# A change to a kernel

A Trainium2 kernel in Tile for eight cores. Each change is traced through the code before it is run; then its result is given, and at the end why.

## The inputs

From the reference program:

~~~python
kernel_name = 'mk_adaln_d1_jaxref_r8_597daf'
~~~

The reference program's inputs, by name, type and shape, before any split over the cores:

~~~text
L0_attn_x: bfloat16 [4, 512, 128]
L0_attn_emb_weight: bfloat16 [32, 16]
L0_attn_qkv_w: bfloat16 [3072, 128]
L0_attn_o_w: bfloat16 [128, 1024]
L0_ffn_router_w: bfloat16 [160, 128]
L0_ffn_expert_bias: bfloat16 [160]
L0_ffn_w_gate: bfloat16 [160, 64, 128]
L0_ffn_w_down: bfloat16 [160, 128, 64]
L0_ffn_w_gate_shared: bfloat16 [64, 128]
L0_ffn_w_down_shared: bfloat16 [128, 64]
L0_c: bfloat16 [4, 128]
L0_wmod: bfloat16 [128, 768]
~~~

## The kernel

This version passes the check below.

~~~python
import numpy as np
import ml_dtypes
from concourse import mybir
import concourse.bass as bass
BF = mybir.dt.bfloat16
F32 = mybir.dt.float32
I32 = mybir.dt.int32
AF = mybir.ActivationFunctionType
OP = mybir.AluOpType
AX = mybir.AxisListType
OKSUM = 128 * 32 + 16 * 512
LOWS = [0, 1, 2, 3, 4, 5, 6, 7, 8, 12, 16, 23, 32, 46, 64, 91]
def input_shard_spec():
    return {
        "L0_attn_x": (("core_a", "core_b"), None, None),
        "L0_c": (("core_a", "core_b"), None),
    }
def _bucket(rel):
    a = abs(rel)
    b = max(k for k in range(16) if LOWS[k] <= a)
    return b + (16 if rel > 0 else 0)
def _bias_select():
    d = np.zeros((2, 32, 512), np.float32)
    for half, s in ((0, 1), (1, -1)):
        far = 31 if s > 0 else 15
        for n in range(511):
            d[half, _bucket(s * (255 - n)), n] += 1.0
            d[half, far, n] -= 1.0
    return d
def kernel(tc, ins, outs):
    nc = tc.nc
    bf16 = ml_dtypes.bfloat16
    eye = np.eye(128, dtype=np.float32)
    c_sel = nc.inline_tensor(_bias_select().astype(bf16), name="c_sel")
    c_perm = nc.inline_tensor(np.stack([np.concatenate([eye[::-1], eye], 1), np.concatenate([eye, eye[::-1]], 1)]).astype(bf16), name="c_perm")
    c_eye = nc.inline_tensor(eye.astype(bf16), name="c_eye")
    c_selx = nc.inline_tensor(np.repeat(eye[0:32, 0:32], 64, axis=1).astype(bf16), name="c_selx")
    c_eye32 = nc.inline_tensor(eye, name="c_eye32")
    x = ins["L0_attn_x"]
    cv = ins["L0_c"]
    wmod = ins["L0_wmod"]
    qkv = ins["L0_attn_qkv_w"]
    o_w = ins["L0_attn_o_w"]
    emb = ins["L0_attn_emb_weight"]
    rw = ins["L0_ffn_router_w"]
    eb = ins["L0_ffn_expert_bias"]
    wg = ins["L0_ffn_w_gate"].rearrange("e i h -> (e i) h")
    wd = ins["L0_ffn_w_down"]
    wgs = ins["L0_ffn_w_gate_shared"]
    wds = ins["L0_ffn_w_down_shared"]
    b_dram = nc.dram_tensor("b_scr", [16, 512], F32)
    e_dram = nc.dram_tensor("e_scr", [16, 512], BF)
    c_dram = [nc.dram_tensor(f"c_scr{t}", [128, 128], BF) for t in range(2)]
    from contextlib import ExitStack
    ET = mybir.EngineType
    with ExitStack() as st:
        cst = st.enter_context(tc.sbuf_pool(name="cst", bufs=1))
        wrk = st.enter_context(tc.sbuf_pool(name="wrk", bufs=3))
        prg = st.enter_context(tc.sbuf_pool(name="prg", bufs=6))
        srg = st.enter_context(tc.sbuf_pool(name="srg", bufs=20))
        big = st.enter_context(tc.psum_pool(name="big", bufs=2))
        st.enter_context(tc.manual_schedule(engines={ET.PE, ET.Activation, ET.DVE, ET.Pool, ET.SP}))
        st_a = ExitStack()
        epl = st_a.enter_context(tc.sbuf_pool(name="epl", bufs=1))
        pp = st.enter_context(tc.psum_pool(name="pp", bufs=1))
        wup = cst.tile([128, 512], BF, name="wup")
        nc.vector.memset(wup[:], 0.0)
        pe_half = nc.tensor.snap(nc.tensor.partition_id() % 2)
        xt = cst.tile([128, 4, 128], BF, name="xt")
        nc.sync.dma_start(out=xt[:], in_=x[0].rearrange("(a p) d -> p a d", p=128))
        cT = cst.tile([128, 1], BF, name="cT")
        nc.scalar.dma_start(out=cT[:], in_=cv.rearrange("o d -> d o"))
        nc.scalar.preload_act_table_set("natural_log_exp_and_others")
        sel = cst.tile([32, 2, 512], BF, name="sel")
        nc.gpsimd.dma_start(out=sel[:], in_=c_sel.rearrange("o p f -> p o f"))
        em = cst.tile([32, 16], BF, name="em")
        nc.gpsimd.dma_start(out=em[:], in_=emb[:, :])
        p_half = nc.gpsimd.snap(nc.gpsimd.partition_id() % 2)
        perm = cst.tile([128, 256], BF, name="perm")
        nc.gpsimd.dma_start(out=perm[:], in_=c_perm[bass.ds(p_half, 1), :, :].rearrange("o p f -> p (o f)"))
        wm = cst.tile([128, 768], BF, name="wm")
        nc.sync.dma_start(out=wm[:], in_=wmod[:, :])
        wq = cst.tile([128, 3072], BF, name="wq")
        for j in range(3):
            nc.sync.dma_start_transpose(out=wq[:, 1024 * j:1024 * j + 1024].unsqueeze(1), in_=qkv[1024 * j:1024 * j + 1024, :])
        wgT = cst.tile([128, 10240], BF, name="wgT")
        wdD = cst.tile([128, 20480], BF, name="wdD")
        owT = cst.tile([128, 8, 128], BF, name="owT")
        rwT = cst.tile([128, 160], BF, name="rwT")
        wgsT = cst.tile([128, 64], BF, name="wgsT")
        xres = cst.tile([128, 2, 128], BF, name="xres")
        def fuse_wd(eng, k):
            o = 1 if k >= 8 else 0
            blk = wdD[64:128, 2048 * k:2048 * k + 2048].rearrange("p (k r) -> p k r", r=256)
            eng.tensor_copy(blk[:, :, o:o + 128], blk[:, :, o + 127:o + 255])
        def wd_ap(p):
            c = 256 * p + (1 if p >= 64 else 0)
            return wdD[:, c:c + 128]
        def warm(pool, tag, n):
            wps = pool.tile([128, 512], F32, name="wps", tag=tag)
            for _ in range(n):
                nc.tensor.matmul(wps[:], lhsT=wup[:, 0:128], rhs=wup[:], start=True, stop=True)
        one_k = cst.tile([1, 128], BF, name="one_k")
        one_c = cst.tile([128, 1], F32, name="one_c")
        madd = cst.tile([128, 4], F32, name="madd")
        V = cst.tile([128, 4, 16, 65], BF, name="V")
        nc.vector.memset(one_k[:], 1.0)
        eps = cst.tile([128, 1], F32, name="eps")
        nc.vector.memset(eps[:], 1e-5)
        nhalf = cst.tile([128, 4], F32, name="nhalf")
        nc.vector.memset(nhalf[:], -0.5)
        nc.vector.memset(one_c[:], 1.0)
        nc.vector.memset(madd[:], 0.0)
        nc.vector.memset(madd[:, 1::2], 1.0)
        nc.vector.memset(V[:, :, :, 64:65], 1.0)
        cex = cst.tile([128, 1], F32, name="cex")
        crec = cst.tile([128, 1], F32, name="crec")
        sc32 = cst.tile([128, 1], F32, name="sc32")
        schl = cst.tile([128, 2], BF, name="schl")
        schl_b = cst.tile([128, 2, 128], BF, name="schl_b")
        modg = cst.tile([128, 2, 128], F32, name="modg")
        gsgn = cst.tile([128, 2, 128], F32, name="gsgn")
        gate = cst.tile([128, 2, 128], F32, name="gate")
        modc = cst.tile([128, 4], F32, name="modc")
        st1 = cst.tile([128, 4, 6], F32, name="st1")
        mv1 = cst.tile([128, 4, 2], F32, name="mv1")
        rs1 = cst.tile([128, 4], F32, name="rs1")
        xn = cst.tile([128, 4, 128], BF, name="xn")
        hT = cst.tile([128, 512], BF, name="hT")
        hTq = cst.tile([128, 256], BF, name="hTq")
        warm(big, "big", 3)
        e_ps = pp.tile([16, 512], F32, name="e_ps", tag="a")
        nc.tensor.matmul(e_ps[:], lhsT=em[:], rhs=sel[:, bass.ds(pe_half, 1), :].rearrange("p o f -> p (o f)"), start=True, stop=True)
        warm(big, "big", 1)
        e_sb = cst.tile([16, 512], BF, name="e_sb")
        nc.scalar.activation(cex[:], cT[:], AF.Exp, scale=-1.0)
        for a in range(4):
            nc.vector.bn_stats(st1[:, a, :], xt[:, a, :])
        for a in range(4):
            nc.vector.bn_aggr(mv1[:, a, :], st1[:, a, :])
        nc.vector.tensor_scalar(cex[:], cex[:], 1.0, None, OP.add)
        nc.vector.reciprocal(crec[:], cex[:])
        nc.vector.tensor_mul(sc32[:], cT[:], crec[:])
        nc.vector.tensor_copy(schl[:, 0:1], sc32[:])
        nc.vector.tensor_sub(schl[:, 1:2], sc32[:], schl[:, 0:1])
        nc.scalar.activation(rs1[:], mv1[:, :, 1], AF.Ln, bias=eps[:])
        nc.scalar.activation(rs1[:], rs1[:], AF.Exp, scale=-0.5)
        nc.scalar.activation(e_sb[:], e_ps[:], AF.Exp)
        nc.gpsimd.dma_start(out=e_dram[:, :], in_=e_sb[:])
        nc.gpsimd.tensor_scalar(schl_b[:], schl[:].unsqueeze(2).to_broadcast([128, 2, 128]), 2.0, None, OP.mult)
        modc_ps = pp.tile([128, 4], F32, name="modc_ps", tag="k")
        for n, j in enumerate((0, 1, 3, 4)):
            for z in range(2):
                nc.tensor.matmul(modc_ps[:, n:n + 1], lhsT=wm[:, 128 * j:128 * j + 128], rhs=schl[:, z:z + 1], start=(z == 0), stop=(z == 1))
        warm(big, "big", 1)
        wps = big.tile([128, 512], F32, name="wps", tag="big")
        nc.tensor.matmul(wps[:, 0:256], lhsT=wup[:, 0:128], rhs=wup[:, 0:256], start=True, stop=True)
        nmr = cst.tile([128, 1], F32, name="nmr")
        nc.vector.tensor_scalar(nmr[:], mv1[:, 3, 0:1], rs1[:, 3:4], -1.0, OP.mult, OP.mult)
        for a in range(3):
            nc.vector.tensor_scalar(xn[:, a, :], xt[:, a, :], mv1[:, a, 0:1], rs1[:, a:a + 1], OP.subtract, OP.mult)
        nc.scalar.activation(xn[:, 3, :], xt[:, 3, :], AF.Identity, scale=rs1[:, 3:4], bias=nmr[:])
        nc.vector.tensor_add(modc[:], modc_ps[:], madd[:])
        hq_ps = pp.tile([128, 256], F32, name="hq_ps", tag="q")
        h_ps = [pp.tile([128, 256], F32, name=f"h_ps{z}", tag="va"[z]) for z in range(2)]
        for a in range(4):
            xa = xn[:, bass.ds(pe_half * (3 - 2 * a) + a, 1), :].rearrange("p o d -> p (o d)")
            if a < 2:
                nc.tensor.matmul(hq_ps[:, 128 * a:128 * a + 128], lhsT=xa, rhs=perm[:, 128:256], start=True, stop=True)
            nc.tensor.matmul(h_ps[a // 2][:, 128 * (a % 2):128 * (a % 2) + 128], lhsT=xa, rhs=perm[:, 0:128], start=True, stop=True)
        warm(big, "big", 1)
        nc.scalar.activation(hTq[:], hq_ps[:], AF.Identity, scale=modc[:, 1:2], bias=modc[:, 0:1])
        for z in range(2):
            nc.vector.tensor_scalar(hT[:, 256 * z:256 * z + 256], h_ps[z][:], modc[:, 1:2], modc[:, 0:1], OP.mult, OP.add)
        idn = cst.tile([128, 128], BF, name="idn")
        nc.sync.dma_start(out=idn[:], in_=c_eye[:, :])
        idn32 = cst.tile([128, 128], F32, name="idn32")
        nc.sync.dma_start(out=idn32[:], in_=c_eye32[:, :])
        ebias = cst.tile([1, 160], BF, name="ebias")
        nc.sync.dma_start(out=ebias[:], in_=eb[:].unsqueeze(0))
        wds_n = cst.tile([128, 64], BF, name="wds_n")
        nc.sync.dma_start(out=wds_n[:], in_=wds[:, :])
        selx = cst.tile([32, 32, 64], BF, name="selx")
        nc.sync.dma_start(out=selx[:].rearrange("p e i -> p (e i)"), in_=c_selx[:, :])
        s_half = nc.sync.snap(nc.sync.partition_id() % 2)
        E = epl.tile([128, 16, 384], BF, name="E")
        base = e_dram[:, :]
        for g in range(4):
            src = bass.AP(base.tensor, 4 * g * 512, [[1, 128], [512, 4], [1, 384]])
            nc.sync.dma_start(out=E[:, 4 * g:4 * g + 4, :], in_=src)
        nc.sync.dma_start_transpose(out=owT[:], in_=o_w[:, :])
        nc.sync.dma_start_transpose(out=rwT[:].unsqueeze(1), in_=rw[:, :])
        nc.sync.dma_start_transpose(out=wgsT[:].unsqueeze(1), in_=wgs[:, :])
        for t in range(2):
            nc.sync.dma_start(out=xres[:, t, :], in_=x[0, bass.ds(s_half * (384 - 256 * t) + 128 * t, 128), :])
        for q in range(4):
            nc.sync.dma_start_transpose(out=wgT[:, 2560 * q:2560 * q + 2560].unsqueeze(1), in_=wg[2560 * q:2560 * q + 2560, :])
        wd_flat = wd[:, :, :]
        def load_wd(q):
            r0 = 4096 * q - (q == 4)
            nc.sync.dma_start_transpose(
                out=wdD[:, 4096 * q:4096 * q + 4096].unsqueeze(1),
                in_=bass.AP(wd_flat.tensor, 64 * r0, [[64, 4096], [1, 128]]))
        for q in range(4):
            load_wd(q)
        QT = cst.tile([128, 8, 256], BF, name="QT")
        KT = cst.tile([128, 8, 512], BF, name="KT")
        aT = cst.tile([128, 8, 2, 128], BF, name="aT")
        rec = cst.tile([128, 8, 2, 2, 1], F32, name="rec")
        Pt, Av, As, Tp, Sp = {}, {}, {}, {}, {}
        ORD = [(1, 0, 2, 3), (2, 1, 0, 3)]
        def evac(eng, out, in_):
            if eng is nc.scalar:
                nc.scalar.activation(out, in_, AF.Copy)
            else:
                eng.tensor_copy(out, in_)
        def proj_q(p, eng=nc.vector):
            q_ps = pp.tile([128, 256], F32, name="q_ps", tag="v" if p == 1 else "q")
            nc.tensor.matmul(q_ps[:], lhsT=wq[:, 128 * p:128 * p + 128], rhs=hTq[:], start=True, stop=True)
            evac(eng, QT[:, p, :], q_ps[:])
        def proj_k(p):
            k_ps = pp.tile([128, 512], F32, name="k_ps", tag="k")
            nc.tensor.matmul(k_ps[:], lhsT=wq[:, 1024 + 128 * p:1024 + 128 * p + 128], rhs=hT[:], start=True, stop=True)
            nc.vector.tensor_copy(KT[:, p, :], k_ps[:])
        def proj_v(a, g, eng, tag="v"):
            v_ps = pp.tile([128, 8, 64], F32, name="v_ps", tag=tag)
            nc.tensor.matmul(v_ps[:], lhsT=hT[:, 128 * a:128 * a + 128], rhs=wq[:, 2048 + 512 * g:2048 + 512 * g + 512], start=True, stop=True)
            pend.append((eng, V[:, a, 8 * g:8 * g + 8, 0:64], v_ps[:]))
        pend = []
        def evac_v():
            while pend:
                evac(*pend.pop(0))
        def scores(i, slots=range(4)):
            t, p = divmod(i, 8)
            if i not in Sp:
                Sp[i] = big.tile([128, 2, 4, 128], F32, name="s_ps", tag="big")
                Pt[i] = prg.tile([128, 2, 4, 128], BF, name="P", tag="p2")
            for s_ in slots:
                ka = ORD[t][s_]
                for h in range(2):
                    nc.tensor.matmul(
                        Sp[i][:, h, s_, :],
                        lhsT=KT[64 * h:64 * h + 64, p, 128 * ka:128 * ka + 128],
                        rhs=QT[64 * h:64 * h + 64, p, 128 * t:128 * t + 128], start=True, stop=True)
        def expo(i, a=0, b=4):
            nc.scalar.activation(Pt[i][:, :, a:b, :], Sp[i][:, :, a:b, :], AF.Exp, scale=0.125)
        def emul(i):
            t, p = divmod(i, 8)
            P = Pt[i]
            Eb = E[:, 2 * p:2 * p + 2, :].rearrange("p h (s q) -> p h s q", q=128)
            if i < 5:
                nc.gpsimd.tensor_mul(P[:, :, 0:2, :], P[:, :, 0:2, :], Eb[:, :, 0:2, :])
            elif t == 0:
                nc.gpsimd.tensor_mul(P[:, :, 0, :], P[:, :, 0, :], Eb[:, :, 0, :])
            else:
                nc.gpsimd.tensor_mul(P[:, :, 0, :], P[:, :, 0, :], Eb[:, :, 0, :])
        def emul_v(i):
            t, p = divmod(i, 8)
            P = Pt[i]
            Eb = E[:, 2 * p:2 * p + 2, :].rearrange("p h (s q) -> p h s q", q=128)
            b = 3 if t else 2
            nc.vector.tensor_mul(P[:, :, 1:b, :], P[:, :, 1:b, :], Eb[:, :, 1:b, :])
        def av_mm(i):
            t, p = divmod(i, 8)
            P = Pt[i]
            avb = pp.tile([128, 512], F32, name="av", tag="v" if i >= 8 and i % 2 else "a")
            av = avb[:, 0:130].rearrange("p (h d) -> p h d", h=2)
            Av[i] = av
            if i >= 5:
                nc.tensor.matmul(avb[:, 256:512], lhsT=wup[:, 0:128], rhs=wup[:, 0:256], start=True, stop=True)
            for h in range(2):
                for n, s_ in enumerate((3, 2, 1, 0)):
                    nc.tensor.matmul(av[:, h, :], lhsT=P[:, h, s_, :], rhs=V[:, ORD[t][s_], 2 * p + h, :], start=(n == 0), stop=(n == 3))
        def norm(i):
            t, p = divmod(i, 8)
            av = Av[i]
            nc.vector.reciprocal(rec[:, p, t], av[:, :, 64:65])
            As[i] = wrk.tile([128, 2, 64], BF, name="a_sb")
            nc.vector.tensor_mul(As[i][:], av[:, :, 0:64], rec[:, p, t].to_broadcast([128, 2, 64]))
        def transp_mm(i, a_sb):
            t_ps = pp.tile([128, 128], F32, name="t_ps", tag="q")
            nc.tensor.matmul(t_ps[:], lhsT=a_sb[:].rearrange("p h d -> p (h d)"), rhs=perm[:, 128:256], start=True, stop=True)
            Tp[i] = t_ps
        def transp_evac(i, eng):
            t, p = divmod(i, 8)
            evac(eng, aT[:, p, t, :], Tp[i][:])
        rga = cst.tile([128, 128], F32, name="rga")
        xdg = cst.tile([128, 2, 128], F32, name="xdg")
        rw32 = cst.tile([128, 160], F32, name="rw32")
        wdsT = cst.tile([64, 128], BF, name="wdsT")
        cntE = cst.tile([16, 1], F32, name="cntE")
        ejk = cst.tile([16, 512], BF, name="ejk")
        lok = cst.tile([128, 32], F32, name="lok")
        cnt = cst.tile([128, 1], F32, name="cnt")
        okf = cst.tile([1, 1], I32, name="okf")
        att, xps, lgp, cbp, acc, Su, Ct = {}, {}, {}, {}, {}, {}, {}
        def gates():
            modg_ps = pp.tile([128, 2, 128], F32, name="modg_ps", tag="a")
            for n, j in enumerate((2, 5)):
                for z in range(2):
                    nc.tensor.matmul(modg_ps[:, n, :], lhsT=schl_b[:, z, :], rhs=wm[:, 128 * j:128 * j + 128], start=(z == 0), stop=(z == 1))
            nc.scalar.activation(modg[:], modg_ps[:], AF.Copy)
        def gate_ops(k, z):
            if z == 0:
                nc.gpsimd.tensor_scalar(gsgn[:, k, :], modg[:, k, :], 0.0, -0.5, OP.is_ge, OP.add)
            if z == 1:
                nc.gpsimd.tensor_mul(gate[:, k, :], modg[:, k, :], gsgn[:, k, :])
            if z == 2:
                nc.gpsimd.tensor_scalar(gate[:, k, :], gate[:, k, :], 0.25, 2.0, OP.max, OP.mult)
            if z == 3:
                if k == 0:
                    nc.scalar.activation(rga[:], gate[:, 0, :], AF.Ln, scale=0.25)
                    nc.scalar.activation(rga[:], rga[:], AF.Exp, scale=-1.0)
                nc.gpsimd.tensor_mul(gate[:, k, :], gate[:, k, :], gsgn[:, k, :])
        def aside(i):
            if i in (1, 2, 3, 4):
                gate_ops(0, i - 1)
            if i == 5:
                nc.gpsimd.tensor_mul(rga[:], rga[:], gsgn[:, 0, :])
            if i == 9:
                nc.gpsimd.tensor_mul(xdg[:], xres[:], rga[:].unsqueeze(1).to_broadcast([128, 2, 128]))
            if i == 8:
                nc.gpsimd.tensor_copy(rw32[:], rwT[:])
            if i == 8:
                ds_ps = pp.tile([64, 128], BF, name="ds_ps", tag="k")
                nc.tensor.transpose(ds_ps[:], wds_n[:], idn[:])
                nc.vector.tensor_copy(wdsT[:], ds_ps[:])
        x1 = cst.tile([128, 2, 128], F32, name="x1")
        st2 = cst.tile([128, 2, 6], F32, name="st2")
        mv2 = cst.tile([128, 2, 2], F32, name="mv2")
        rs2 = cst.tile([128, 2], F32, name="rs2")
        xn2 = cst.tile([128, 2, 128], F32, name="xn2")
        hhi = cst.tile([128, 2, 128], BF, name="hhi")
        hfu = cst.tile([128, 2, 128], F32, name="hfu")
        prb = cst.tile([128, 2, 160], F32, name="prb")
        prz = cst.tile([128, 2, 160], F32, name="prz")
        msk = prz
        mx8 = cst.tile([128, 2, 8], F32, name="mx8")
        sm = cst.tile([128, 2], F32, name="sm")
        rsm = cst.tile([128, 2], F32, name="rsm")
        cmb = cst.tile([128, 2, 160], BF, name="cmb")
        cbT = cst.tile([128, 2, 128], BF, name="cbT")
        cb0 = cst.tile([32, 2, 128], BF, name="cb0")
        ssh = cst.tile([64, 2, 128], BF, name="ssh")
        xsh = cst.tile([128, 2, 128], F32, name="xsh")
        yt = hfu
        NS = 16
        def ptile(shape, dt, name):
            return pp.tile(shape, dt, name=name, tag="k")
        def oproj(t, ps):
            if t not in att:
                att[t] = ptile([128, 128], F32, f"att{t}")
            for p in ps:
                nc.tensor.matmul(att[t][:], lhsT=aT[:, p, t, :], rhs=owT[:, p, :], start=(p == 0), stop=False)
            if 7 in ps:
                nc.tensor.matmul(att[t][:], lhsT=idn32[:], rhs=xdg[:, t, :], start=False, stop=True)
        def x1_stage(t):
            nc.vector.tensor_mul(x1[:, t, :], att[t][:], gate[:, 0, :])
            nc.vector.bn_stats(st2[:, t, :], x1[:, t, :])
            nc.vector.bn_aggr(mv2[:, t, :], st2[:, t, :])
        def rstd(t, eng):
            r = rs2[:, t:t + 1]
            if eng is nc.scalar:
                nc.scalar.activation(r, mv2[:, t, 1:2], AF.Ln, bias=eps[:])
                nc.scalar.activation(r, r, AF.Exp, scale=-0.5)
            else:
                nc.gpsimd.tensor_scalar(r, mv2[:, t, 1:2], 1e-5, None, OP.add)
                nc.gpsimd.tensor_tensor(r, r, nhalf[:, 0:1], OP.pow)
        def xn_stage(t):
            nc.vector.tensor_scalar(xn2[:, t, :], x1[:, t, :], mv2[:, t, 0:1], rs2[:, t:t + 1], OP.subtract, OP.mult)
        def x2_mm(t):
            xps[t] = ptile([128, 128], F32, f"x2_ps{t}")
            nc.tensor.transpose(xps[t][:], xn2[:, t, :], idn32[:])
        def x2_evac(t):
            nc.vector.tensor_scalar(hfu[:, t, :], xps[t][:], modc[:, 3:4], modc[:, 2:3], OP.mult, OP.add)
            nc.vector.tensor_copy(hhi[:, t, :], hfu[:, t, :])
        def lg_mm(t):
            lgp[t] = ptile([128, 160], F32, f"lg_ps{t}")
            nc.tensor.matmul(lgp[t][:], lhsT=one_k[:], rhs=ebias[:], start=True, stop=False)
            nc.tensor.matmul(lgp[t][:], lhsT=hfu[:, t, :], rhs=rw32[:], start=False, stop=True)
        def lg_post(t):
            nc.vector.max(mx8[:, t, :], lgp[t][:])
            nc.vector.match_replace(prz[:, t, :], mx8[:, t, :], lgp[t][:], -3.0e38)
        def mask(t):
            nc.gpsimd.tensor_scalar(msk[:, t, :], prz[:, t, :], -2.9e38, None, OP.is_le)
        def probs(t):
            nc.scalar.activation(prb[:, t, :], lgp[t][:], AF.Tanh, scale=0.5)
        def cmb_vec(t):
            nc.vector.scalar_tensor_tensor(cmb[:, t, :], prb[:, t, :], 1.0, msk[:, t, :], OP.add, OP.mult, accum_out=sm[:, t:t + 1])
        def cmb_mm(t):
            cbp[t] = ptile([128, 2, 128], BF, f"cb_ps{t}")
            nc.tensor.transpose(cbp[t][:, 0, :], cmb[:, t, 2 * NS:160], idn[:])
            nc.tensor.transpose(cbp[t][0:32, 1, :], cmb[:, t, 0:2 * NS], idn[:])
        def cb_evac(t):
            nc.vector.tensor_copy(cbT[:, t, :], cbp[t][:, 0, :])
            nc.gpsimd.dma_start(out=bass.AP(c_dram[t][:, :].tensor, 0, [[128, 64], [8192, 2], [1, 128]]), in_=cbT[:, t, :])
            nc.vector.tensor_copy(cb0[:, t, :], cbp[t][0:32, 1, :])
        def fetch(t, c):
            C = crg.tile([128, 16, 128], BF, name="C", tag="c4")
            Ct[t, c] = C
            for par in range(2):
                src = bass.AP(c_dram[t][:, :].tensor, par * 8192 + (c - 1) * 2048, [[0, 64], [128, 16], [1, 128]])
                nc.sync.dma_start(out=C[64 * par:64 * par + 64, :, :], in_=src)
        Ups = {}
        def silu(t, g):
            nc.scalar.activation(Su[t, g][:], Ups[t, g][:], AF.Silu)
        def up(t, g, act=True):
            Su[t, g] = srg.tile([128, 8, 128], BF, name="S", tag="s2")
            u_ps = big.tile([128, 8, 128], F32, name="u_ps", tag="big")
            Ups[t, g] = u_ps
            for j in range(8):
                p = 8 * g + j
                nc.tensor.matmul(u_ps[:, j, :], lhsT=wgT[:, 128 * p:128 * p + 128], rhs=hhi[:, t, :], start=True, stop=True)
            if act:
                silu(t, g)
        def weigh(t, g):
            S = Su[t, g]
            if 8 * g < NS:
                for z in range(2):
                    cs_ps = pp.tile([128, 4, 128], F32, name="cs_ps", tag="qv"[z])
                    for j in range(4):
                        p = 8 * g + 4 * z + j
                        nc.tensor.matmul(cs_ps[:, j, :], lhsT=selx[:, 2 * p:2 * p + 2, :], rhs=cb0[:, t, :], start=True, stop=True)
                    nc.vector.tensor_mul(S[:, 4 * z:4 * z + 4, :], S[:, 4 * z:4 * z + 4, :], cs_ps[:])
            else:
                o = 8 * (g % 2)
                nc.vector.tensor_mul(S[:], S[:], Ct[t, g // 2][:, o:o + 8, :])
        def down(t, g):
            if g == 0:
                acc[t] = pp.tile([128, 128], F32, name=f"acc{t}", tag="ak"[t])
            for j in range(8):
                p = 8 * g + j
                nc.tensor.matmul(acc[t][:], lhsT=Su[t, g][:, j, :], rhs=wd_ap(p), start=(p == 0), stop=(p == 79))
        sps = {}
        def shared_up():
            sh_ps = ptile([64, 2, 128], F32, "sh_ps")
            nc.tensor.matmul(sh_ps[:], lhsT=wgsT[:], rhs=hhi[:], start=True, stop=True)
            nc.scalar.activation(ssh[:], sh_ps[:], AF.Silu)
        def shared_down():
            sps[0] = ptile([128, 2, 128], F32, "os_ps")
            for t in range(2):
                nc.tensor.matmul(sps[0][:, t, :], lhsT=ssh[:, t, :], rhs=wdsT[:], start=True, stop=True)
        def shared_add():
            nc.vector.tensor_mul(xsh[:], sps[0][:], gate[:, 1:2, :].to_broadcast([128, 2, 128]))
            nc.gpsimd.tensor_add(xsh[:], xsh[:], x1[:])
            nc.vector.tensor_scalar(rsm[:], sm[:], 2e-9, 0.4, OP.add, OP.mult)
            nc.vector.reciprocal(rsm[:], rsm[:])
        def finish(t, yout):
            nc.vector.scalar_tensor_tensor(yt[:, t, :], acc[t][:], rsm[:, t:t + 1], gate[:, 1, :], OP.mult, OP.mult)
            nc.vector.tensor_add(yout[:, t, :], yt[:, t, :], xsh[:, t, :])
        def range_check(k):
            if k == 0:
                nc.vector.tensor_scalar(ejk[:], e_sb[:], 1e-10, None, OP.is_ge)
                nc.vector.scalar_tensor_tensor(ejk[:], e_sb[:], 1e10, ejk[:], OP.is_le, OP.mult, accum_out=cntE[:])
                recf = rec[:].rearrange("p a b c o -> p (a b c o)")
                nc.vector.tensor_scalar(lok[:], recf, 1e-30, None, OP.is_ge)
                nc.vector.scalar_tensor_tensor(lok[:], recf, 1e20, lok[:], OP.is_le, OP.mult, accum_out=cnt[:])
            else:
                ok_ps = ptile([1, 1], F32, "ok_ps")
                nc.tensor.matmul(ok_ps[:], lhsT=cnt[:], rhs=one_c[:], start=True, stop=False)
                nc.tensor.matmul(ok_ps[:], lhsT=cntE[:], rhs=one_c[0:16, :], start=False, stop=True)
                nc.vector.tensor_copy(okf[:], ok_ps[:])
        proj_q(0, nc.scalar)
        for z in range(2):
            k_ps = pp.tile([128, 256], F32, name="k_ps", tag="ka"[z])
            nc.tensor.matmul(k_ps[:], lhsT=wq[:, 1024:1152], rhs=hT[:, 256 * z:256 * z + 256], start=True, stop=True)
            nc.vector.tensor_copy(KT[:, 0, 256 * z:256 * z + 256], k_ps[:])
        proj_q(1)
        scores(0)
        expo(0)
        proj_k(1)
        proj_v(0, 0, nc.scalar, "a")
        proj_v(1, 0, nc.scalar)
        evac_v()
        emul(0)
        for i in range(16):
            if i > 0:
                expo(i)
            evac_v()
            if 4 <= i:
                transp_evac(i - 4, nc.vector)
            if i < 6:
                proj_k(i + 2)
                proj_q(i + 2)
            if i + 1 < 16:
                scores(i + 1)
            if i >= 6:
                emul_v(i - 1)
            if i == 13:
                xn_stage(0)
            if i == 11:
                oproj(0, [7])
            if i == 0:
                gates()
            if i >= 2:
                av_mm(i - 2)
                norm(i - 2)
            if i >= 3:
                transp_mm(i - 3, As[i - 3])
            if i < 6:
                proj_v((2, 3, 0, 1, 2, 3)[i], (0, 0, 1, 1, 1, 1)[i], nc.vector if i == 0 else nc.scalar)
            if i > 0:
                emul(i)
            aside(i)
            if i == 10:
                oproj(0, range(7))
            if i == 11:
                x1_stage(0)
            if i == 12:
                rstd(0, nc.scalar)
            if i == 13:
                x2_mm(0)
            if i == 14:
                x2_evac(0)
            if i == 15:
                lg_mm(0)
        A, B = 0, 1
        nc.scalar.preload_act_table_set("silu_and_others")
        emul_v(15)
        transp_evac(12, nc.vector)
        lg_post(0)
        mask(0)
        up(A, 0, False)
        probs(0)
        silu(A, 0)
        av_mm(14)
        norm(14)
        transp_mm(13, As[13])
        transp_evac(13, nc.vector)
        av_mm(15)
        norm(15)
        transp_mm(14, As[14])
        cmb_vec(0)
        transp_evac(14, nc.vector)
        up(A, 1)
        transp_mm(15, As[15])
        cmb_mm(0)
        transp_evac(15, nc.vector)
        cb_evac(0)
        oproj(1, range(8))
        x1_stage(1)
        rstd(1, nc.gpsimd)
        st_a.close()
        crg = st.enter_context(tc.sbuf_pool(name="crg", bufs=6, reuse_waits="tile"))
        y = cst.tile([128, 2, 128], BF, name="y")
        y2 = cst.tile([128, 2, 128], BF, name="y2")
        fuse_wd(nc.gpsimd, 0)
        fuse_wd(nc.gpsimd, 1)
        for z in range(4):
            gate_ops(1, z)
        for k in range(2, 8):
            fuse_wd(nc.gpsimd, k)
        load_wd(4)
        for c in range(1, 5):
            fetch(A, c)
        up(A, 2)
        weigh(A, 0)
        xn_stage(1)
        up(A, 3)
        down(A, 0)
        x2_mm(1)
        x2_evac(1)
        up(A, 4)
        weigh(A, 1)
        lg_mm(1)
        lg_post(1)
        up(A, 5)
        mask(1)
        probs(1)
        down(A, 1)
        up(A, 6)
        cmb_vec(1)
        up(A, 7)
        cmb_mm(1)
        cb_evac(1)
        for c in range(1, 5):
            fetch(B, c)
        shared_up()
        up(A, 8)
        shared_down()
        range_check(0)
        up(A, 9)
        shared_add()
        range_check(1)
        for k in range(8, 10):
            fuse_wd(nc.gpsimd, k)
        downs = [(A, 2), (A, 3), (B, 0), (B, 1), (A, 4), (A, 5), (A, 6), (A, 7), (B, 2), (B, 3), (A, 8), (A, 9), (B, 4), (B, 5), (B, 6), (B, 7), (B, 8), (B, 9)]
        for n in range(len(downs) + 1):
            if n < 10:
                up(B, n)
            if n < len(downs):
                weigh(*downs[n])
            if n >= 1:
                down(*downs[n - 1])
                if downs[n - 1][1] == 9:
                    finish(downs[n - 1][0], y)
        okv = nc.values_load(okf[0:1, 0:1], min_val=0, max_val=16384)
        with tc.If(okv < OKSUM):
            eb_ps = ptile([16, 512], F32, "eb_ps")
            nc.tensor.matmul(eb_ps[:], lhsT=em[:], rhs=sel[:, bass.ds(pe_half, 1), :].rearrange("p o f -> p (o f)"), start=True, stop=True)
            eb_sb = prg.tile([16, 512], F32, name="eb_sb", tag="p2")
            nc.vector.tensor_copy(eb_sb[:, 0:512], eb_ps[:])
            nc.sync.dma_start(out=b_dram[:, :], in_=eb_sb[:, 0:512])
            bbase = b_dram[:, :]
            for p in range(8):
                a_sb = [wrk.tile([128, 2, 64], BF, name="a_sb") for _ in range(2)]
                for h in range(2):
                    B = prg.tile([128, 512], F32, name="B", tag="p2")
                    nc.sync.dma_start(out=B[:, 0:384], in_=bass.AP(bbase.tensor, (2 * p + h) * 512, [[1, 128], [1, 384]]))
                    for qt in range(2):
                        f_ps = pp.tile([128, 512], F32, name="f_ps", tag="v")
                        nc.tensor.matmul(f_ps[:], lhsT=QT[64 * h:64 * h + 64, p, 128 * qt:128 * qt + 128], rhs=KT[64 * h:64 * h + 64, p, :], start=True, stop=True)
                        sf = prg.tile([128, 512], F32, name="sf", tag="p2")
                        nc.vector.tensor_scalar(sf[:, 0:512], f_ps[:], 0.125, None, OP.mult)
                        for a in range(2 + qt):
                            o = 128 * (1 - a + qt)
                            nc.vector.tensor_add(sf[:, 128 * a:128 * a + 128], sf[:, 128 * a:128 * a + 128], B[:, o:o + 128])
                        mxr = wrk.tile([128, 1], F32, name="mxr")
                        nc.vector.reduce_max(mxr[:], sf[:, 0:512], axis=AX.X)
                        nc.vector.tensor_scalar(mxr[:], mxr[:], -1.0, None, OP.mult)
                        lsum = wrk.tile([128, 1], F32, name="lsum")
                        pf = prg.tile([128, 1024], BF, name="pf", tag="p2")
                        nc.scalar.activation(pf[:, 0:512], sf[:, 0:512], AF.Exp, bias=mxr[:], accum_out=lsum[:])
                        nc.vector.reciprocal(lsum[:], lsum[:])
                        tp_ps = ptile([128, 512], BF, "tp_ps")
                        for a in range(4):
                            nc.tensor.transpose(tp_ps[:, 128 * a:128 * a + 128], pf[:, 128 * a:128 * a + 128], idn[:])
                        nc.vector.tensor_copy(pf[:, 512:1024], tp_ps[:])
                        fo_ps = pp.tile([128, 64], F32, name="fo_ps", tag="a")
                        for a in range(4):
                            nc.tensor.matmul(fo_ps[:], lhsT=pf[:, 512 + 128 * a:640 + 128 * a], rhs=V[:, a, 2 * p + h, 0:64], start=(a == 0), stop=(a == 3))
                        nc.vector.tensor_scalar(a_sb[qt][:, h, :], fo_ps[:], lsum[:], None, OP.mult)
                for qt in range(2):
                    transp_mm(8 * qt + p, a_sb[qt])
                    transp_evac(8 * qt + p, nc.vector)
            att.clear()
            for t in range(2):
                oproj(t, range(8))
                x1_stage(t)
                rstd(t, nc.gpsimd)
                xn_stage(t)
                x2_mm(t)
                x2_evac(t)
                lg_mm(t)
                lg_post(t)
                mask(t)
                probs(t)
                cmb_vec(t)
                cmb_mm(t)
                cb_evac(t)
            shared_up()
            shared_down()
            shared_add()
            for t in range(2):
                for g in range(10):
                    if g % 2 == 0 and 8 * g >= NS:
                        fetch(t, g // 2)
                    up(t, g)
                    weigh(t, g)
                    down(t, g)
            for t in range(2):
                finish(t, y2)
            nc.gpsimd.tensor_copy(y[:], y2[:])
        every = cst.tile([128, 8, 256], BF, name="every")
        with tc.collective(replica_groups=[list(range(8))], shared_outs=[every[:]], sems=1) as cc:
            (recv,) = cc.sems
            cc.remote_dma_broadcast_einops(every[:], y[:].rearrange("p t d -> p (t d)"), remote_sem=recv, repeat="R p f -> S p R f")
            cc.wait_inc(recv, 16, acquire=[every[:]])
        for t in range(2):
            for k, eng in enumerate((nc.sync, nc.scalar)):
                dst = bass.AP(outs[0][:, :, :].tensor, 128 * (128 * t + k * (384 - 256 * t)), [[128, 128], [512 * 128, 4], [1, 128]])
                eng.dma_start(out=dst, in_=every[:, k::2, 128 * t:128 * t + 128])
~~~

## The check

Each version is built for the chip and then run in the instruction-level simulator with its race detector on. The run must end, and the outputs must be finite and agree with the reference within bounds. A version can fail by a data race, a semaphore race, a deadlock, NaN or inf, wrong values, a read of memory that it has not written, or a refusal by the build. The simulator fills memory that was never written with NaN and refuses most reads of bytes that still belong to an earlier tile. Tile gives a tile its slot at its first write; tiles of one tag take their slots in the order in which the code first writes them, while other ready work may be reordered; a deadlock over slots is found when the kernel is built.

## Change 1, to the kernel above

~~~diff
--- before.py
+++ after.py
@@ -308,18 +308,20 @@
             if z == 2:
                 nc.gpsimd.tensor_scalar(gate[:, k, :], gate[:, k, :], 0.25, 2.0, OP.max, OP.mult)
             if z == 3:
-                if k == 0:
-                    nc.scalar.activation(rga[:], gate[:, 0, :], AF.Ln, scale=0.25)
-                    nc.scalar.activation(rga[:], rga[:], AF.Exp, scale=-1.0)
                 nc.gpsimd.tensor_mul(gate[:, k, :], gate[:, k, :], gsgn[:, k, :])
         def aside(i):
-            if i in (1, 2, 3, 4):
+            if i in (1, 2, 3):
                 gate_ops(0, i - 1)
-            if i == 5:
+            if i == 6:
+                nc.scalar.activation(rga[:], gate[:, 0, :], AF.Ln, scale=0.25)
+                nc.scalar.activation(rga[:], rga[:], AF.Exp, scale=-1.0)
+            if i == 7:
+                gate_ops(0, 3)
+            if i == 8:
                 nc.gpsimd.tensor_mul(rga[:], rga[:], gsgn[:, 0, :])
             if i == 9:
                 nc.gpsimd.tensor_mul(xdg[:], xres[:], rga[:].unsqueeze(1).to_broadcast([128, 2, 128]))
-            if i == 8:
+            if i == 10:
                 nc.gpsimd.tensor_copy(rw32[:], rwT[:])
             if i == 8:
                 ds_ps = pp.tile([64, 128], BF, name="ds_ps", tag="k")
@@ -382,7 +384,7 @@
             nc.vector.max(mx8[:, t, :], lgp[t][:])
             nc.vector.match_replace(prz[:, t, :], mx8[:, t, :], lgp[t][:], -3.0e38)
         def mask(t):
-            nc.gpsimd.tensor_scalar(msk[:, t, :], prz[:, t, :], -2.9e38, None, OP.is_le)
+            nc.vector.tensor_scalar(msk[:, t, :], prz[:, t, :], -2.9e38, None, OP.is_le)
         def probs(t):
             nc.scalar.activation(prb[:, t, :], lgp[t][:], AF.Tanh, scale=0.5)
         def cmb_vec(t):
@@ -484,17 +486,25 @@
                 proj_q(i + 2)
             if i + 1 < 16:
                 scores(i + 1)
+            if i == 13:
+                x2_mm(0)
             if i >= 6:
                 emul_v(i - 1)
-            if i == 13:
-                xn_stage(0)
+            if i == 14:
+                lg_mm(0)
             if i == 11:
                 oproj(0, [7])
+                x1_stage(0)
             if i == 0:
                 gates()
             if i >= 2:
                 av_mm(i - 2)
                 norm(i - 2)
+            if i == 13:
+                x2_evac(0)
+            if i == 14:
+                lg_post(0)
+                mask(0)
             if i >= 3:
                 transp_mm(i - 3, As[i - 3])
             if i < 6:
@@ -504,90 +514,87 @@
             aside(i)
             if i == 10:
                 oproj(0, range(7))
-            if i == 11:
-                x1_stage(0)
             if i == 12:
                 rstd(0, nc.scalar)
-            if i == 13:
-                x2_mm(0)
-            if i == 14:
-                x2_evac(0)
-            if i == 15:
-                lg_mm(0)
+                xn_stage(0)
         A, B = 0, 1
         nc.scalar.preload_act_table_set("silu_and_others")
-        emul_v(15)
-        transp_evac(12, nc.vector)
-        lg_post(0)
-        mask(0)
         up(A, 0, False)
         probs(0)
         silu(A, 0)
+        transp_evac(12, nc.vector)
         av_mm(14)
+        emul_v(15)
         norm(14)
         transp_mm(13, As[13])
         transp_evac(13, nc.vector)
         av_mm(15)
         norm(15)
         transp_mm(14, As[14])
+        transp_evac(14, nc.vector)
         cmb_vec(0)
-        transp_evac(14, nc.vector)
         up(A, 1)
         transp_mm(15, As[15])
+        transp_evac(15, nc.vector)
         cmb_mm(0)
-        transp_evac(15, nc.vector)
         cb_evac(0)
         oproj(1, range(8))
         x1_stage(1)
-        rstd(1, nc.gpsimd)
         st_a.close()
         crg = st.enter_context(tc.sbuf_pool(name="crg", bufs=6, reuse_waits="tile"))
         y = cst.tile([128, 2, 128], BF, name="y")
         y2 = cst.tile([128, 2, 128], BF, name="y2")
+        rstd(1, nc.gpsimd)
         fuse_wd(nc.gpsimd, 0)
         fuse_wd(nc.gpsimd, 1)
-        for z in range(4):
-            gate_ops(1, z)
-        for k in range(2, 8):
-            fuse_wd(nc.gpsimd, k)
-        load_wd(4)
         for c in range(1, 5):
             fetch(A, c)
+        load_wd(4)
         up(A, 2)
         weigh(A, 0)
         xn_stage(1)
         up(A, 3)
-        down(A, 0)
         x2_mm(1)
         x2_evac(1)
-        up(A, 4)
+        down(A, 0)
         weigh(A, 1)
         lg_mm(1)
         lg_post(1)
-        up(A, 5)
         mask(1)
+        up(A, 4)
         probs(1)
+        cmb_vec(1)
         down(A, 1)
-        up(A, 6)
-        cmb_vec(1)
-        up(A, 7)
         cmb_mm(1)
         cb_evac(1)
+        for k in range(2, 5):
+            fuse_wd(nc.gpsimd, k)
+        for z in range(4):
+            gate_ops(1, z)
+        for k in range(5, 8):
+            fuse_wd(nc.gpsimd, k)
         for c in range(1, 5):
             fetch(B, c)
+        up(A, 5)
+        up(A, 6)
         shared_up()
-        up(A, 8)
+        up(A, 7)
         shared_down()
         range_check(0)
+        up(A, 8)
         up(A, 9)
+        for k in range(8, 10):
+            fuse_wd(nc.gpsimd, k)
+        up(B, 0)
+        weigh(A, 2)
+        up(B, 1)
         shared_add()
         range_check(1)
-        for k in range(8, 10):
-            fuse_wd(nc.gpsimd, k)
-        downs = [(A, 2), (A, 3), (B, 0), (B, 1), (A, 4), (A, 5), (A, 6), (A, 7), (B, 2), (B, 3), (A, 8), (A, 9), (B, 4), (B, 5), (B, 6), (B, 7), (B, 8), (B, 9)]
+        down(A, 2)
+        downs = [(A, 3), (B, 0), (B, 1), (A, 4), (A, 5), (A, 6), (A, 7), (A, 8), (A, 9), (B, 2), (B, 3), (B, 4), (B, 5), (B, 6), (B, 7), (B, 8), (B, 9)]
         for n in range(len(downs) + 1):
-            if n < 10:
-                up(B, n)
+            if n + 2 < 10:
+                up(B, n + 2)
             if n < len(downs):
                 weigh(*downs[n])
             if n >= 1:
~~~

### Trace

1. The diff, hunk by hunk.
 - `gate_ops`/`aside`: the `rga` Ln/Exp pair moves to i=6, the sign multiply (z=3) to i=7, `rga*gsgn` to i=8, and `rw32` to i=10.
 - `mask`: Pool becomes DVE, on `msk` (alias of `prz`).
 - Loop body: `x1_stage(0)` stays at i=11, but right after `oproj(0,[7])`. `xn_stage(0)` moves to i=12; `x2_mm(0)` stays at i=13 but earlier in the trip, and `x2_evac(0)` moves to i=13. `lg_mm(0)`, `lg_post(0)` and `mask(0)` move to i=14. PSUM tag "k" is used.
 - Tail: `emul_v(15)` comes after `av_mm(14)`, evacuations move, and `rstd(1)` follows `st_a.close()`.
 - FFN: fetches precede `load_wd(4)`; `fuse_wd`, `gate_ops(1,·)`, the ups and `shared_*` are reordered; `up(B,0)`, `up(B,1)`, `weigh(A,2)` and `down(A,2)` leave the loop; `downs` loses (A,2) and the loop issues `up(B, n + 2)`.

2. Does `rga` still see an unsigned gate? At i=1,2,3, `gate_ops(0,0..2)` builds gsgn, |gate|/2 and max/mult. The Ln at i=6 reads `gate[:, 0, :]`, which is positive. The sign multiply is at i=7, a write after that read in trace order. Then `rga*gsgn` at i=8 and `xdg` at i=9. The only later reader of the signed gate 0 is `x1_stage(0)` at i=11. Values are unchanged.

3. `rw32` is written by Pool at i=10 and first read by `lg_mm(0)` at i=14. `rwT` was loaded long before. Closed.

4. Is `mask` legal on DVE? It is an in-place fp32 `tensor_scalar` with `is_le` on SBUF, with input and output at identical addresses and start partition 0. The Trainium skill's VectorE page warns about partial overlap in the two-port mode; here port 1 reads and writes the same half. It follows `match_replace` on DVE, a same-engine read after write which that page says needs a semaphore; Tile's tracker sees `prz` written then read and orders it. Legal.

5. Tag "k" (one slot) through the loop: ds_ps at i=8, att0 at i=10, x2_ps0 at i=13, lg_ps0 at i=14.
 - i=11, PE: scores(12), `oproj(0,[7])`, av_mm(9). aT[7] comes from `transp_evac(7)` (i-4=7) at the top of the trip. DVE: transp_evac(7), emul_v(10), x1_stage(0), norm(9). x1_stage waits for `oproj(0,[7])`, which waits on DVE only for the earlier evacuation. No cycle.
 - i=12, Act: expo(12), then rstd(0), needing mv2 from i=11. DVE: norm(10), then xn_stage(0), which waits on that rstd. expo(12) needs scores(12) from i=11. No cycle.
 - i=13, PE: scores(14), x2_mm(0), av_mm(11). x2_mm waits on xn_stage(0) from i=12, and att0 was freed by x1_stage. DVE: emul_v(12), norm(11), x2_evac(0); both PE products precede in PE order.
 - i=14, PE: scores(15), lg_mm(0), av_mm(12). hfu was written at i=13. DVE: norm(12), lg_post(0), mask(0).
 Every wait points backwards in trace order.

6. Tail. `up(A,0)` needs hhi[:,0], written at i=13, and a big slot: Sp[14], freed by expo(14). `probs(0)` runs after expo(15) and the set preload; lg_ps0 is freed by lg_post and probs before `cmb_mm(0)` takes "k". Does `av_mm(15)` read P[15] before E is applied? `emul_v(15)` is traced after av_mm(14) and before av_mm(15), and DVE reaches it after transp_evac(12), whose matmul was at i=15. Tag q alternates: transp_mm(13) after evac(12), 14 after evac(13), 15 after evac(14). The wrk pool has three slots: As[14] reuses As[11], whose reader ran at i=14. As[15] reuses As[12], read at i=15. Closed.

7. E is released at `st_a.close()`; its last readers, `emul(15)` and `emul_v(15)`, are traced before it. The crg tiles overlay that space with `reuse_waits="tile"`, and the first writers are the SP fetches. `rstd(1)` touches only rs2, mv2 and nhalf, so crossing the close matters nothing.

8. SP queue: fetch(A,1..4), load_wd(4), fetch(B,1..4). Does any Pool wait close a loop? fetch(A) waits on the c_dram[0] DMA, issued by Pool before `rstd(1)`. fetch(B) waits on the c_dram[1] DMA, issued by Pool after fuse 0 and 1, which need only load_wd(0). fuse 8 waits on load_wd(4), ahead of fetch(B). crg has six slots: A takes four, B1 and B2 two. B3 waits for weigh(A,3) to free C(A,1); B4 waits for weigh(A,5). Those weighs need A fetches only, and the first B consumer, weigh(B,2), stands after (A,9). No cycle.

9. Is each wdD block fused before use? fuse k covers p=8k..8k+7, exactly what down(·,k) reads. fuse 0,1 precede down(A,0); fuse 2..7 come after down(A,1) and before down(A,2); fuse 8,9 precede the loop, with load_wd(4) before them. Closed.

10. FFN "k" order: att1, x2_ps1, lg_ps1, cb_ps1, sh_ps, os_ps, ok_ps, acc1. PE: up(A,2), cs(A,0), up(A,3), x2_mm(1), down(A,0), cs(A,1), lg_mm(1), up(A,4), down(A,1), cmb_mm(1). DVE: weigh(A,0), xn_stage(1), x2_evac(1), weigh(A,1), lg_post, mask, cmb_vec, cb_evac. cmb_vec(1) needs probs(1), behind silu(A,4), which needs up(A,4); that precedes down(A,1). os_ps is read in shared_add, before ok_ps; acc1 opens at down(B,0), after the okf copy. acc0 takes "a" after norm(14).

11. `gate[:,1]` is finished by Pool (z=0..3) before shared_add reads it; modg came from i=0. hhi[:,1] is written by x2_evac(1), before shared_up and up(B,0).

12. The loop has 17 downs. n=0: up(B,2), weigh(A,3). n=1: up(B,3), weigh(B,0), down(A,3). n=7: up(B,9), weigh(A,8). n=9: down(A,9), finish(A). n=17: down(B,9), finish(B). With A0, A1, A2 outside, each (t,g) is weighed and summed once; p=0 starts and p=79 stops in order. srg has 20 slots for 20 S tiles. No index is missing.

13. Weighing: the riskiest new access is `x2_mm(0)` ahead of av_mm(11) on PE, closed by `xn_stage(0)` standing in trip 12 after `rstd(0)`. No fault emerged, so a pass is expected, with residual doubt on slot and DMA ordering inside the builder.

Verdict before the run: it passes the check (chance of passing: 89 in 100).

### Result

The version passed the check.

## Why change 1 passed

A near version deadlocked:

~~~text
concourse.bass_interp.DeadlockException: Deadlock detected!
Tile ok_ps_1329 (needed by I-1330, InstMatmult from kernel.py::462) is waiting for a slot of tag 'k' of pool 'pp' (bufs=1); all of that tag's slots are held by acc1_1211.
If the tiles on a line above must be live at the same time, raise bufs= for their tag or give some of them another tag.
Core 0, ins I-1331, InstMatmult from kernel.py::463 deadlocked waiting for instruction I-1330, InstMatmult from kernel.py::462 to start in instruction I-1331
Core 0, ins I-1332, InstTensorCopy from kernel.py::464 deadlocked waiting for instruction I-1331, InstMatmult from kernel.py::463 to complete in instruction I-1332
[cut]
~~~

From that version to this one:

~~~diff
--- before.py
+++ after.py
@@ -568,5 +568,9 @@
         cmb_mm(1)
         cb_evac(1)
-        for k in range(2, 8):
+        for k in range(2, 5):
+            fuse_wd(nc.gpsimd, k)
+        for z in range(4):
+            gate_ops(1, z)
+        for k in range(5, 8):
             fuse_wd(nc.gpsimd, k)
         for c in range(1, 5):
@@ -577,7 +581,6 @@
         up(A, 7)
         shared_down()
+        range_check(0)
         up(A, 8)
-        for z in range(4):
-            gate_ops(1, z)
         up(A, 9)
         for k in range(8, 10):
@@ -586,4 +589,6 @@
         weigh(A, 2)
         up(B, 1)
+        shared_add()
+        range_check(1)
         down(A, 2)
         downs = [(A, 3), (B, 0), (B, 1), (A, 4), (A, 5), (A, 6), (A, 7), (A, 8), (A, 9), (B, 2), (B, 3), (B, 4), (B, 5), (B, 6), (B, 7), (B, 8), (B, 9)]
@@ -593,10 +598,4 @@
             if n < len(downs):
                 weigh(*downs[n])
-            if n == 5:
-                shared_add()
-            if n == 6:
-                range_check(0)
-            if n == 8:
-                range_check(1)
             if n >= 1:
                 down(*downs[n - 1])
~~~

Tag `"k"` of pool `pp` has one slot, and `acc1` takes it: `tag="ak"[t]` with t=1 gives `"k"`. It opens at `down(B, 0)`, loop trip n=2, and its last reader is `finish(B, ...)` at n=17. No other `"k"` tile can be written in between.

Here `shared_add()` and `range_check(1)` stand before `down(A, 2)` and before the loop. So `os_ps` is read, then `ok_ps` is written and copied by `nc.vector.tensor_copy(okf[:], ok_ps[:])`, and only then does `acc1` take the slot.

The near version called `range_check(1)` at n == 8, after `down(B, 0)` and `down(B, 1)`. The message names exactly this: `ok_ps_1329` waits for a slot of tag 'k', held by `acc1_1211`. The PE matmuls into `ok_ps` stand ahead of the remaining `down(B, ...)` matmuls that `finish(B, ...)` needs, so the slot could not be freed. I-1331 and I-1332 wait behind I-1330.

The deciding rule comes from the check's text, the message and the code: one slot, taken in the order of first writes and held until its last use, with PE's order fixed as written by `tc.manual_schedule`. The kernel before the change kept the same order, with `range_check(1)` ahead of its loop. The passing run settles nothing about the chip.

The trace in hindsight. The forecast was right. Step 10 decided it: "acc1 opens at down(B,0), after the okf copy" is the order the near version broke. Step 2 is false in "The only later reader of the signed gate 0 is `x1_stage(0)`": `x1_stage(1)` in the tail and both calls in the fallback read `gate[:, 0, :]` too, which changes nothing since the sign multiply comes earlier. Step 5's list of tag "k" through the loop omits `proj_k(2)` to `proj_k(7)` at i=0 to 5, which are finished before `ds_ps`. Step 13 ranked `x2_mm(0)` riskiest, while the near run failed on the slot order of tag `"k"`. The result settles its doubt about slots, since a deadlock over slots is found when the kernel is built.

To carry over. When a call is moved past the opening of a long-lived accumulator, list every tile of that accumulator's one-slot tag in order of first write, and check that none falls between the accumulator's first write and its last read.
